# A change to a kernel

A Trainium2 kernel in raw Bass. Each change is traced through the code before it is run; then its result is given, and at the end why.

## The inputs

From the reference program:

~~~python
kernel_name = 'mk_conv_attn_hybrid_d4_conv_nchw256_r4_8990c9'
~~~

The reference program's inputs, by name, type and shape:

~~~text
x: float32 [32, 64, 16, 16]
L0_conv_dw0_w: float32 [64, 1, 3, 3]
L0_conv_dw0_s: float32 [64]
L0_conv_dw0_b: float32 [64]
L0_conv_f0_w1: float32 [128, 64, 1, 1]
L0_conv_f0_s1: float32 [128]
L0_conv_f0_b1: float32 [128]
L0_conv_f0_w2: float32 [64, 128, 1, 1]
L0_conv_f0_s2: float32 [64]
L0_conv_f0_b2: float32 [64]
L0_conv_wq: float32 [64, 64]
L0_conv_wkv: float32 [128, 64]
L0_conv_pos: float32 [1, 49, 64]
L0_conv_scale_p: float32 [1, 1, 64]
L0_conv_dwc_w: float32 [16, 1, 5, 5]
L0_conv_dwc_b: float32 [16]
L0_conv_proj_w: float32 [64, 64]
L0_conv_proj_b: float32 [64]
L0_conv_dw1_w: float32 [64, 1, 3, 3]
L0_conv_dw1_s: float32 [64]
L0_conv_dw1_b: float32 [64]
L0_conv_f1_w1: float32 [128, 64, 1, 1]
L0_conv_f1_s1: float32 [128]
L0_conv_f1_b1: float32 [128]
L0_conv_f1_w2: float32 [64, 128, 1, 1]
L0_conv_f1_s2: float32 [64]
L0_conv_f1_b2: float32 [64]
L1_conv_fc1_w: float32 [16, 64]
L1_conv_ln_g: float32 [16]
L1_conv_ln_b: float32 [16]
L1_conv_fc2_w: float32 [64, 16]
L1_conv_x_weight: float32 [1]
L2_attn_W_x: float32 [128, 64]
L2_attn_b_x: float32 [128]
L2_attn_W_slice: float32 [16, 16]
L2_attn_b_slice: float32 [16]
L2_attn_W_temp: float32 [1, 16]
L2_attn_b_temp: float32 [1]
L2_attn_W_out: float32 [64, 128]
L2_attn_b_out: float32 [64]
L2_ffn_U_i: float32 [64, 64]
L2_ffn_V_i: float32 [64, 64]
L2_ffn_b_i: float32 [64]
L2_ffn_U_f: float32 [64, 64]
L2_ffn_V_f: float32 [64, 64]
L2_ffn_b_f: float32 [64]
L2_ffn_U_c: float32 [64, 64]
L2_ffn_V_c: float32 [64, 64]
L2_ffn_b_c: float32 [64]
L2_ffn_U_o: float32 [64, 64]
L2_ffn_V_o: float32 [64, 64]
L2_ffn_b_o: float32 [64]
L3_attn_q_weight: float32 [64, 64]
L3_ffn_gate_w: float32 [64, 16]
L3_ffn_gate_b: float32 [16]
L3_ffn_w1: float32 [16, 64, 128]
L3_ffn_w2: float32 [16, 64, 128]
L3_ffn_w3: float32 [16, 128, 64]
~~~

## The kernel

This version passes the check below. Parts that the changes do not touch are left out, as marked.

~~~python
from contextlib import ExitStack
import numpy as np
import concourse.bass as bass
from concourse import mybir
ALU = mybir.AluOpType
ACT = mybir.ActivationFunctionType
AXX = mybir.AxisListType.X
F32 = mybir.dt.float32
F16 = mybir.dt.float16
BF16 = mybir.dt.bfloat16
P = 128
C = 64
B = 32
HB = B // 2
SIDE = 16
HW = SIDE * SIDE
COLS = HB * HW
TW = 512
TILES = COLS // TW
# ... lines 20 to 24 left out
HD = 16
# ... lines 26 to 58 left out
def tile_of(ap, t):
    return ap[:, bass.ds(t * TW, TW)]
# ... lines 61 to 76 left out
        def sb(name, shape, dt=F32):
            return c.enter_context(nc.sbuf_tensor(f"L{layer}_{name}", shape, dt))
        sem = c.enter_context(StageSemaphores(nc, f"L{layer}"))
        taps = sb("taps", [P, 9])
        diag = sb("diag", [P, len(PE_TAPS), P])
# ... lines 82 to 91 left out
        down_done, branch_ready, out_ready, stat_ready = (sem("down_done"), sem("branch_ready"),
                                                          sem("out_ready"), sem("stat_ready"))
        if layer == 0:
            scale_ready, weights_ready = sem("scale_ready"), sem("weights_ready")
# ... lines 96 to 276 left out
                dve.tensor_scalar(diag[:, n, :], p["ident"], taps[:, q:q + 1], None, ALU.mult)\
# ... lines 278 to 303 left out
def attention_stage(nc, m, x2):
# ... lines 305 to 313 left out
    with ExitStack() as c:
        def sb(name, shape, dt=F32):
            return c.enter_context(nc.sbuf_tensor(f"att_{name}", shape, dt))
        sem = c.enter_context(StageSemaphores(nc, "att"))
        sc, wq, wk, floor, pos, pad, xw, val = (m.att[n] for n in "sc wq wk floor pos pad xw val".split())
        bias, pad_norm = sb("bias", [P, 1]), sb("pad_norm", [P, 5, 2])
# ... lines 320 to 336 left out
        bank = m.bank
# ... lines 338 to 384 left out
        def _(pe):
# ... lines 386 to 435 left out
            def kv_mixed(G, j):
# ... lines 437 to 444 left out
                for a in range(2):
                    r = slice(SLOT * a, SLOT * (a + 1))
                    for h in range(2):
                        out = mixed_kv(j)[C * h:C * (h + 1), a * TW:a * TW + MW]
                        pe.matmul(out, kn[r, G % 2, j * P + C * h:j * P + C * (h + 1)],
                                  valm[r, j, h].rearrange("p w n -> p (w n)"), start=True, stop=False,
                                  skip_group_check=True)
                        mm = pe.matmul(out.rearrange("p (w n) -> p w n", w=W)[:, :, C:HC],
                                       pad[r, 4, C * h:C * (h + 1)],
                                       p["padind"][r, :].rearrange("p (w n) -> p w n", w=W), start=False, stop=True,
                                       skip_group_check=True)
# ... lines 456 to 536 left out
        def _(act):
# ... lines 538 to 571 left out
            def root(G):
                act.wait_ge(s["s2_ready"], G + 1)
                act.wait_ge(s["s6_ready"], G + 1)
                if G:
                    act.wait_ge(s["kn_ready"], G)
                act.activation(roots[:], norms[:], ACT.Sqrt).then_inc(s["root_ready"], 1)
# ... lines 578 to 589 left out
            def finish_run(r):
# ... lines 591 to 600 left out
                for j in range(n):
                    act.wait_ge(s["proj_done"], done + j + 1)
                    act.activation(proj[:, GU * j * P:GU * (j + 1) * P], bank[YT_BANK[j]][:], ACT.Identity,
                                   bias=bias[:, 0:1]).then_inc(s["proj_ready"], 1)
# ... lines 605 to 631 left out
        def _(dve):
            count = [0]
            def link(ins):
                count[0] += 1
                ins.then_inc(s["setup"], 1)
                dve.wait_ge(s["setup"], count[0])
# ... lines 638 to 677 left out
            def normalise(G):
# ... lines 679 to 683 left out
                dve.tensor_tensor(fk[:], roots[:, 0, 0:8], inverse[:, 0:8], ALU.mult).then_inc(s["inv_ready"], 1)
                dve.wait_ge(s["inv_ready"], 2 * G + 2)
                if G >= 2:
                    dve.wait_ge(s["kv_done"], kv_count(G - 1))
                dve.tensor_tensor(grouped(kn[:, G % 2]), grouped(cube[:, G % 2, 0]),
                                  fk[:].unsqueeze(2).broadcast_to([P, 8, C]), ALU.mult).then_inc(s["kn_ready"], 1)
# ... lines 690 to 708 left out
            def divide(G):
                dve.wait_ge(s["y_done"], kv_count(G + 1))
                ps = wide[3][:].rearrange("p (h n) -> p h n", h=2)[:, :, 0:GU * HC].rearrange(
# ... lines 712 to 716 left out
                dve.reciprocal(den[:, 1], den[:, 0]).then_inc(s["den_ready"], 1)
# ... lines 718 to 727 left out
            def add_conv(r):
# ... lines 729 to 731 left out
                for k in range(n):
                    dve.wait_ge(s["conv_done"], rounds_before(r) + k + 1)
                    y = ysum[:, 0:nu, :].rearrange("p u (h c) -> p (u h) c", h=2).rearrange(
                        "p g (d n) -> p d g n", d=HD)[:, per * k:per * (k + 1)]
# ... lines 736 to 753 left out
            mask_mixed(FULL, 0)
            cube_of(FULL + 1)
            mask_mixed(FULL, 1)
            sum2(FULL + 1)
            mask_mixed(FULL, 2)
            sum6(FULL + 1)
            mask_mixed(FULL, 3)
            normalise(FULL + 1)
            divide(FULL)
            for j in range(GU):
# ... lines 764 to 771 stand in the diff
        sem = c.enter_context(StageSemaphores(nc, "wh"))
# ... lines 773 to 889 stand in the diff
            def link(ins):
# ... lines 891 to 998 stand in the diff
    GROUPS = TILES // GT
    with ExitStack() as c:
        def sb(name, shape):
            return c.enter_context(nc.sbuf_tensor(f"{prefix}_{name}", shape, F32))
        sem = c.enter_context(StageSemaphores(nc, prefix))
        sq, dev = sb("sq", [P, GT, TW]), sb("dev", [P, 2, GT, TW])
        std, inv = sb("std", [P, GROUPS, P]), sb("inv", [P, GROUPS, P])
        s = {n: sem(n) for n in ("warm", "centred", "sq_ready", "copied", "var_done", "std_ready", "inv_ready",
                                 "spread_done", "xn_ready")}
        block = c.enter_context(nc.Block())
        bank = m.bank
        CENTRE = (0, 1)
        VAR = (2, 3)
        SPREAD = ((4, 5, 6, 7), (0, 1, 2, 3))
        @block.tensor
        def _(pe):
            def centre(t):
                if t >= 2:
                    pe.wait_ge(s["copied"], t - 1)
                pe.matmul(bank[CENTRE[t % 2]][:], p["center"], tile_of(m.xa, t), start=True, stop=True)\
                  .then_inc(s["centred"], 1)
            def variance(t):
                i, k = t // GT, t % GT
                pe.wait_ge(s["sq_ready"], t + 1)
                for q in range(4):
                    mm = pe.matmul(bank[VAR[i]][32 * q:32 * (q + 1), 0:P],
                                   p["var_rows"][:, 32 * k:32 * (k + 1)], sq[:, k, q * P:(q + 1) * P],
                                   start=(k == 0), stop=(k == GT - 1), skip_group_check=True)
                mm.then_inc(s["var_done"], 1)
            def spread(i):
                pe.wait_ge(s["inv_ready"], i + 1)
                if i:
                    pe.wait_ge(s["copied"], TILES)
                    pe.wait_ge(s["std_ready"], GROUPS)
                for k in range(GT):
                    for q in range(4):
                        r = slice(32 * q, 32 * (q + 1))
                        mm = pe.matmul(bank[SPREAD[i][q]][:, k * P:(k + 1) * P], p["spread"][r, k * P:(k + 1) * P],
                                       inv[r, i, :], start=True, stop=True)
                mm.then_inc(s["spread_done"], 1)
# ... lines 1039 to 1049 left out
        def _(act):
            act.activation(std[:, 0, 0:1], p["ident"][:, 0:1], ACT.Sqrt).then_inc(s["warm"], 1)
            act.wait_ge(s["warm"], 1)
            def root(i):
                act.wait_ge(s["var_done"], GT * (i + 1))
                act.activation(std[:, i, :], bank[VAR[i]][:, 0:P], ACT.Sqrt, bias=m.eps5[:, 0:1])\
                   .then_inc(s["std_ready"], 1)
            for t in range(TILES):
                act.wait_ge(s["copied"], t + 1)
                if t >= GT:
                    act.wait_ge(s["var_done"], t - GT + 1)
                act.activation(sq[:, t % GT, :], dev[:, t // GT, t % GT, :], ACT.Square).then_inc(s["sq_ready"], 1)
# ... lines 1062 to 1065 left out
        def _(dve):
            def copy(t):
                dve.wait_ge(s["centred"], t + 1)
                dve.tensor_copy(dev[:, t // GT, t % GT, :], bank[CENTRE[t % 2]][:]).then_inc(s["copied"], 1)
            def invert(i):
                dve.wait_ge(s["std_ready"], i + 1)
                dve.reciprocal(inv[:, i, :], std[:, i, :]).then_inc(s["inv_ready"], 1)
            def scale(i, chunks):
                dve.wait_ge(s["spread_done"], i + 1)
                dve.wait_ge(s["copied"], GT * (i + 1))
                for q in chunks:
                    dve.tensor_tensor(out_view(i, q), bank[SPREAD[i][q]].rearrange("p (k n) -> p k n", k=GT),
                                      dev[:, i, :, q * P:(q + 1) * P], ALU.mult).then_inc(s["xn_ready"], 1)
# ... lines 1079 to 1087 left out
def slice_attention_stage(nc, m):
    p = m.par
    LOG_NEG_LOG_EPS = float(np.log(-np.log(np.float32(1e-6)), dtype=np.float32))
    with ExitStack() as c:
        def sb(name, shape, dt=F32):
            return c.enter_context(nc.sbuf_tensor(f"sl_{name}", shape, dt))
# ... lines 1094 to 1096 left out
        inv, logit = sb("inv", [P, 2, TW]), sb("logit", [P, 2, TW])
# ... lines 1098 to 1110 left out
        bank = m.bank
        R = 2 * HEADS
        XP, XT, TM, LG, ET, GT, OB = bank[0], bank[1], bank[2], bank[3:5], bank[5], bank[6], bank[7]
        def run(engine, step, between=None):
# ... lines 1115 to 1127 left out
        def _(pe):
            def step(t, k, ahead, first, second, third):
# ... lines 1130 to 1141 left out
                def temperatures():
                    pe.wait_ge(s["xps_ready"], 2 * u + 3)
                    pe.wait_ge(s["iv_ready"], 2 * u + 1)
                    for h in range(2):
                        for q in range(4):
                            mm = pe.matmul(TM[32 * q:32 * (q + 1), 0:P], p["temp_rows"][:, 32 * h:32 * (h + 1)],
                                           xps[:, h, q * P:(q + 1) * P], start=(h == 0), stop=(h == 1),
                                           skip_group_check=True)
# ... lines 1150 to 1154 left out
                def spread(h):
                    pe.wait_ge(s["inv_temp"], u + 1)
                    if h:
                        pe.wait_ge(s["iv_ready"], 2 * u + 2)
                    for q in range(4):
                        mm = pe.matmul(TM[:, q * P:(q + 1) * P], p["temp_spread"][:, (4 * h + q) * P:(4 * h + q + 1) * P],
                                       temp[:], start=True, stop=True)
                    mm.then_inc(s["spread_done"], 1)
# ... lines 1163 to 1249 left out
        def _(dve):
# ... lines 1251 to 1257 left out
            def step(t, k, ahead, first, second, third):
                u = t + 1
                def tokens(h):
                    dve.wait_ge(s["gt_done"], u + 1)
                    dve.wait_ge(s["xpt_done"], 2 * u + h + 1)
                    dve.tensor_copy(xpt[:, 1 - k, :, h * P:(h + 1) * P], XT[:].rearrange("p (q n) -> p q n", q=4))\
                       .then_inc(s["xpt_ready"], 1)
# ... lines 1265 to 1310 left out
                if third:
                    dve.wait_ge(s["o_done"], t + 2)
                    xa = tile_of(m.xa, t - 1)
# ... lines 1314 to 1370 left out
        def _(pool):
# ... lines 1372 to 1381 left out
            for g, n in enumerate("gio"):
                half = 1.0 if n == "g" else 0.5
# ... lines 1384 to 1396 left out
def lstm_stage(nc, m, normed):
# ... lines 1398 to 1402 left out
    with ExitStack() as c:
        def sb(name, shape, dt=F32):
            return c.enter_context(nc.sbuf_tensor(f"ls_{name}", shape, dt))
        xn = m.xn_steps
# ... lines 1407 to 1410 left out
        sq, root, wide_root = sb("sq", [P, 2, 2 * P]), sb("root", [P, 3, 8]), sb("wide_root", [P, 2, 2 * P])
# ... lines 1412 to 1416 left out
        u, bias, vh, vl, h1, h2 = m.u, m.ls_bias, m.vh, m.vl, m.h1, m.h2
# ... lines 1418 to 1421 left out
        bank = m.bank
# ... lines 1423 to 1432 left out
        def spread(n):
            return bank[4 + 2 * n][:, 2 * P:4 * P]
# ... lines 1435 to 1615 left out
            act.sem_inc(s["q_ready"], 1)
# ... lines 1617 to 1735 left out
def sigmoid_attention_stage(nc, m):
    p = m.par
    with ExitStack() as c:
        def sb(name, shape, dt=F32):
            return c.enter_context(nc.sbuf_tensor(f"sg_{name}", shape, dt))
        sem = c.enter_context(StageSemaphores(nc, "sg"))
        x = m.xn.rearrange("p (t n) -> p t n", n=TW)
        qs = m.queries[:].rearrange("p (t n) -> p t n", n=TW)
        xn_bt = m.xn.rearrange("p (b t) -> p b t", b=HB)[:, :, HW - 16:HW]
        queries_bt = m.queries[:].rearrange("p (b t) -> p b t", b=HB)[:, :, HW - 16:HW]
        xt = sb("xt", [P, 2, TW])
# ... lines 1747 to 1753 left out
        bank = m.bank
        SB = (6, 7, 3, 2)
        @block.tensor
        def _(pe):
            def step(t, k, prepare, attend):
# ... lines 1759 to 1769 left out
                def values(b):
                    pe.wait_ge(s["att_ready"], 4 * t + 2 * b + 6)
                    for q in range(2):
                        for h in range(2):
                            mm = pe.matmul(bank[k][C * h:C * (h + 1), b * HW:(b + 1) * HW],
                                           xt[:, k, (2 * b + q) * P + C * h:(2 * b + q) * P + C * (h + 1)],
                                           att[:, 2 * b + h, q * HW:(q + 1) * HW], start=(q == 0), stop=(q == 1),
                                           skip_group_check=True)
# ... lines 1778 to 1819 left out
        def _(dve):
            dve.sem_inc(s["xt_ready"], 1)
            dve.sem_inc(s["out_ready"], 2)
            dve.wait_ge(s["q_done"], 1)
            dve.tensor_copy(queries_bt, bank[4][:, 0:2 * P].rearrange("p (b t) -> p b t", b=HB)).then_inc(s["q_ready"], 1)
            def step(t, k, prepare, attend):
# ... lines 1826 to 1829 left out
                    dve.tensor_copy(xt[:, 1 - k, :], bank[5][:]).then_inc(s["xt_ready"], 1)
                if attend:
                    dve.wait_ge(s["v_done"], 4 * t + 4 + 8)
                    xa = tile_of(m.xa, t)
                    dve.tensor_tensor(xa, bank[k][:], xa, ALU.add).then_inc(s["out_ready"], 1)
# ... lines 1835 to 1850 left out
            dve.tensor_scalar(wscale[:], top[:, 1:2], 2.0 ** 12, None, ALU.mult).then_inc(s["scale_ready"], 1)
# ... lines 1852 to 1854 left out
def route_stage(nc, m):
    p = m.par
    G = TILES * 4 * 2
    with ExitStack() as c:
        def sb(name, shape, dt=F32):
            return c.enter_context(nc.sbuf_tensor(f"ro_{name}", shape, dt))
# ... lines 1861 to 1871 left out
        bank = m.bank
# ... lines 1873 to 1921 left out
            def link(ins):
                count[0] += 1
                ins.then_inc(s["step"], 1)
                dve.wait_ge(s["step"], count[0])
# ... lines 1926 to 1954 left out
def expert_stage(nc, m):
    p = m.par
    GS = 4
    NG = TILES * E // GS
    GT = E // GS
    with ExitStack() as c:
        def sb(name, shape, dt=F32):
            return c.enter_context(nc.sbuf_tensor(f"ex_{name}", shape, dt))
# ... lines 1963 to 2053 left out
        def _(act):
            act.activation(gated[:, 0, 0:1], p["ident"][:, 0:1], ACT.Silu).then_inc(s["warm"], 1)
            act.wait_ge(s["warm"], 1)
            for n in range(TILES * E):
# ... lines 2058 to 2060 left out
                act.activation(gated[:, n % 2, :], pair_of_up(n // GS, 2 * (n % GS))[:], ACT.Silu,
                               scale=m.unscale[:, 0:1]).then_inc(s["gated_ready"], 1)
# ... lines 2063 to 2069 left out
        def _(dve):
            def hidden(n):
# ... lines 2072 to 2078 left out
                if n % E == E // 2 + 1 and t < TILES:
                    dve.wait_ge(s["xh_ready"], t)
                    dve.scalar_tensor_tensor(m.xl[:, t % 2], m.xn[:, t * TW:(t + 1) * TW], XSCALE, m.xh[:, t % 2],
                                             ALU.mult, ALU.subtract).then_inc(s["xl_ready"], 1)
            def weigh(G, r):
# ... lines 2084 to 2087 left out
                if r == 0:
                    dve.wait_ge(d_landed[G % GT], 32 * (t + 1))
# ... lines 2090 to 2109 left out
def build(nc, x, dram, out):
    m = Mem()
    m.x, m.dram, m.out = x, dram, out
    with ExitStack() as c:
        m.chunk = {n: c.enter_context(nc.sbuf_tensor(f"par_{n}", [P, widths(n)], F32)) for n in LAYOUT}
        m.xpad = c.enter_context(nc.sbuf_tensor("xpad", [P, (HB + 1) * PADI + 2 * PADW + 2], F32))
        m.xa = c.enter_context(nc.sbuf_tensor("xa", [P, COLS], F32))
        m.wide = [c.enter_context(nc.psum_tensor(f"wide{k}", [P, 2 * TW], F32)) for k in range(4)]
        m.bank = [m.wide[k // 2][:, k % 2 * TW:(k % 2 + 1) * TW] for k in range(8)]
# ... lines 2119 to 2123 left out
        m.eps5 = m.par["eps5"]
        with ExitStack() as a:
            m.att = {}
            for name, shape in (("sc", [4, P]), ("inv_sc", [P]), ("wq", [P]), ("wk", [P]), ("floor", [P]),
                                ("pos", [2, P]), ("pad", [5, P]), ("xw", [16, P]), ("val", [32, 2, C + NH])):
                m.att[name] = a.enter_context(nc.sbuf_tensor(f"att_{name}", [P] + shape, F32))
            conv_ffn_stage(nc, m, 0, m.xa)
            attention_stage(nc, m, m.xa)
        m.w12 = c.enter_context(nc.sbuf_tensor("w12", [P, 2 * E * HID], F32))
        m.w3 = c.enter_context(nc.sbuf_tensor("w3", [P, E * C], F32))
        m.stats = c.enter_context(nc.sbuf_tensor("stats", [P, HB, 6], F32))
# ... lines 2135 to 2144 stand in the diff
            setup[name] = c.enter_context(nc.sbuf_tensor(name, [P] + shape, dt))
        m.vtop, m.etop, m.vall, m.rscale = (setup[n] for n in "vtop etop vall rscale".split())
        order = list(LAYOUT["rest"])
        first = sum(LAYOUT["rest"][n] for n in order[:order.index("v_i")])
        m.recurrent = m.chunk["rest"][:, first:first + 3 * P]
        m.wtop = c.enter_context(nc.sbuf_tensor("wtop", [P, HW // 16], F32))
        m.wscale = c.enter_context(nc.sbuf_tensor("wscale", [P, 1], F32))
        m.unscale = c.enter_context(nc.sbuf_tensor("unscale", [P, 1], F32))
        m.wh, m.wl = (c.enter_context(nc.sbuf_tensor(n, [P, 2 * E * HID], F16)) for n in ("wh", "wl"))
        m.xh, m.xl = (c.enter_context(nc.sbuf_tensor(n, [P, 2, TW], F16)) for n in ("xh", "xl"))
        outer = c.enter_context(ExitStack())
        m.queries = outer.enter_context(nc.sbuf_tensor("queries", [P, COLS], F32))
        with ExitStack() as r:
# ... lines 2158 to 2161 left out
            m.u, m.vs, m.vh, m.vl, m.ls_bias = (setup[n] for n in "u vs vh vl ls_bias".split())
            m.terms, m.h1, m.h2 = (setup[n] for n in "terms h1 h2".split())
# ... lines 2164 to 2167 left out
            m.xn_steps = r.enter_context(nc.sbuf_tensor("xn_steps", [P, COLS], F32))
            lstm_stage(nc, m, m.xn.rearrange("p (b t) -> p b t", b=HB))
        sigmoid_attention_stage(nc, m)
        outer.close()
        m.route = nc.dram_tensor("route", (TILES, 2, E, TW), F32, kind="Internal").ap()
        layer_norm_stage(nc, m, "ln5", normed)
        route_stage(nc, m)
        expert_stage(nc, m)
def both(w, cols=None):
# ... lines 2177 to 2198 left out
def lay_out(v):
# ... lines 2200 to 2215 left out
    q["scale"] = rows(np.tile(v["L0_conv_scale_p"].reshape(C), 2))
# ... lines 2217 to 2256 left out
    half = (i[:, None] // C == np.arange(32)[None, :] % 2)
    tile = np.arange(32)[None, :] // 2
    q["var_rows"] = np.concatenate([(half & (tile == k)) / f(C) for k in range(4)], 1).astype(f)
    q["spread"] = np.tile(np.concatenate([(half & (tile == k)).T.astype(f) for k in range(4)], 1), (4, 1))
# ... lines 2261 to 2321 left out
~~~

## The check

Each version is built for the chip and then run in the instruction-level simulator with its race detector on. The run must end, and the outputs must be finite and agree with the reference within bounds. A version can fail by a data race, a semaphore race, a deadlock, NaN or inf, wrong values, a read of memory that it has not written, or a refusal by the build. The simulator fills memory that was never written with NaN and refuses most reads of bytes that still belong to an earlier tile. The race detector takes semaphore waits and drains, with what follows from them, as order. Queue order serves between TensorE's matmuls and transposes, except in the row-tile case below; on another engine it does not order a compute instruction's write after an earlier compute instruction's read, whatever the distance. It also counts as data races, when nothing orders them, two engines on one PSUM bank and 32-partition quadrant, reads included; two matmuls from different row tiles of one tiling mode into one bank and quadrant; and two Pool instructions in which different Q7 cores both read or both write the same 16 partitions, the cores being counted from each operand's start partition. A wait on an engine's compute instruction covers its earlier compute instructions. Most reads of SBUF or PSUM bytes last written under another tensor's name are refused, padding included.

## Change 1, to the kernel above

~~~diff
--- before.py
+++ after.py
@@ -764,8 +764,11 @@
                 mask_mixed(FULL + 1, j)
             divide(FULL + 1)
             add_conv(2)
-def whiten_stage(nc, m):
+def two_halves(v):
+    return v.rearrange("p (h n) -> p h n", h=2)
+def whiten_stage(nc, m, out_view):
     p = m.par
+    GT = 4
     with ExitStack() as c:
         def sb(name, shape, dt=F32):
             return c.enter_context(nc.sbuf_tensor(f"wh_{name}", shape, dt))
@@ -773,117 +776,185 @@
         mv = sb("mv", [P, HB, 2])
         st = sb("st", [P, 2, HB])
         gst = sb("gst", [P, 2, HB])
-        gvar, a, b, bc, xv, tmp = (sb(n, [P, HB]) for n in ("gvar", "a", "b", "bc", "xv", "tmp"))
+        gvar, a, b, bc, xv, tmp, square_a = (sb(n, [P, HB]) for n in ("gvar", "a", "b", "bc", "xv", "tmp", "square_a"))
         sums = sb("sums", [P, 4])
         scal = sb("scal", [P, 8])
         h = sb("h", [HB, 8, 2 * HD])
         hs = sb("hs", [HB, 4, 2])
         hT = sb("hT", [2 * HD, HB])
         gate = sb("gate", [P, HB])
-        xc = sb("xc", [P, 2, TW])
-        xt = sb("xt", [P, 2, TW])
-        zero = sb("zero", [P, P])
-        gram = sb("gram", [P, P])
-        half = sb("half", [P, C])
-        sigma = sb("sigma", [P, P])
-        pw = sb("pw", [P, 4, P])
-        wP = sb("wP", [P, P])
-        ga, gb = sb("ga", [P, HB]), sb("gb", [P, HB])
-        rest = sb("rest", [P, 4, TW])
-        names = ("dve_step act_step st_ready pair_done var_ready std_ready sums_ready fold_done mu_ready xm_done "
-                 "xv_ready fc1_done hvar_ready hstd_ready hrelu_ready turn_done ht_ready fc2_done sig_ready "
-                 "centre_ready xc_ready xt_done xt_ready gram_done tile_gram mask_ready folded trace_in trace_done "
-                 "sig_mat prod_done pw_ready wp_ready gate_ready x_ready rest_ready app_done out_ready "
-                 "scale_ready").split()
+        xt = sb("xt", [P, 4, TW])
+        gram = sb("gram", [P, C])
+        sigma, diag = sb("sigma", [P, P]), sb("diag", [P, P])
+        ps, qs = sb("ps", [P, 2, P]), sb("qs", [P, 2, P])
+        half_p, wP = sb("half_p", [P, P]), sb("wP", [P, P])
+        ga, gb, shift = sb("ga", [P, HB]), sb("gb", [P, HB]), sb("shift", [P, 1])
+        rest = sb("rest", [P, TILES, TW])
+        sq, dev = sb("sq", [P, GT, TW]), sb("dev", [P, TILES, TW])
+        std, inv = sb("std", [P, 2, P]), sb("inv", [P, 2, P])
+        names = ("dve_step st_ready pair_done var_ready std_ready sums_ready fold_done xv_ready fc1_done mu_ready "
+                 "xm_done hvar_ready hstd_ready hrelu_ready turn_done ht_ready fc2_done sig_ready scale_ready "
+                 "xc_ready xt_done xt_ready gram_done gram_copied folded trace_in trace_done p_ready pair_product "
+                 "q_ready cube_done wp_ready shift_done shift_ready gate_ready rest_ready app_done out_ready "
+                 "centred sq_ready copied var_done root_ready inv_ready spread_done xn_ready").split()
         s = {n: sem(n) for n in names}
         block = c.enter_context(nc.Block())
         bank = m.bank
+        SPREAD = ((6, 7, 6, 7), (0, 1, 2, 3))
         @block.tensor
         def _(pe):
-            pe.sem_inc(s["tile_gram"], 2)
-            pe.sem_inc(s["xt_done"], 2)
+            def tokens(t):
+                pe.wait_ge(s["xc_ready"], 2 * t + 2)
+                if t >= 4:
+                    pe.wait_ge(s["xt_ready"], t - 3)
+                for q in range(4):
+                    mm = pe.transpose(bank[t % 4][:, q * P:(q + 1) * P], tile_of(m.xn, t)[:, q * P:(q + 1) * P],
+                                      p["ident"])
+                mm.then_inc(s["xt_done"], 1)
+            def products(t):
+                pe.wait_ge(s["xt_ready"], t + 1)
+                for q in range(4):
+                    for n in range(2):
+                        o = xt[:, t % 4, q * P + C * n:q * P + C * (n + 1)]
+                        mm = pe.matmul(bank[7][C * n:C * (n + 1), 0:C], o, o, start=(t == 0 and q == 0),
+                                       stop=(t == TILES - 1 and q == 3), skip_group_check=True)
+                mm.then_inc(s["gram_done"], 1)
             pe.wait_ge(s["st_ready"], 1)
-            pe.matmul(bank[0][:, 0:2 * HB], p["pair"], st[:], start=True, stop=True).then_inc(s["pair_done"], 1)
+            pe.matmul(bank[4][:, 0:2 * HB], p["pair"], st[:], start=True, stop=True).then_inc(s["pair_done"], 1)
             pe.wait_ge(s["sums_ready"], 1)
-            pe.matmul(bank[1][:, 0:2], p["fold"], sums[:, 0:2], start=True, stop=True).then_inc(s["fold_done"], 1)
-            pe.matmul(bank[2][0:HB, 0:2 * HD], xv[:], p["fc1"], start=True, stop=True).then_inc(s["fc1_done"], 1)
+            pe.matmul(bank[4][:, 0:1], p["fold"], sums[:, 0:1], start=True, stop=True).then_inc(s["fold_done"], 1)
+            tokens(0)
+            tokens(1)
+            pe.wait_ge(s["xv_ready"], 1)
+            pe.matmul(bank[5][:, 0:1], p["fold"], sums[:, 1:2], start=True, stop=True).then_inc(s["fold_done"], 1)
+            pe.matmul(bank[6][0:HB, 0:2 * HD], xv[:], p["fc1"], start=True, stop=True).then_inc(s["fc1_done"], 1)
+            tokens(2)
+            tokens(3)
+            products(0)
+            products(1)
             pe.wait_ge(s["mu_ready"], 1)
-            pe.matmul(bank[3][:, 0:1], p["mean"], sums[:, 3:4], start=True, stop=True).then_inc(s["xm_done"], 1)
+            pe.matmul(bank[5][:, 0:1], p["mean"], sums[:, 3:4], start=True, stop=True).then_inc(s["xm_done"], 1)
+            tokens(4)
+            tokens(5)
+            products(2)
+            products(3)
+            tokens(6)
+            tokens(7)
+            products(4)
             pe.wait_ge(s["hrelu_ready"], 1)
-            pe.transpose(bank[2][0:2 * HD, 0:HB], h[:, 7, :], p["ident"][0:HB, 0:HB]).then_inc(s["turn_done"], 1)
+            pe.transpose(bank[6][0:2 * HD, 0:HB], h[:, 7, :], p["ident"][0:HB, 0:HB]).then_inc(s["turn_done"], 1)
+            products(5)
             pe.wait_ge(s["ht_ready"], 1)
-            pe.matmul(bank[4][:, 0:HB], p["fc2"][0:2 * HD, :], hT[:], start=True, stop=True)\
+            pe.matmul(bank[6][:, 0:HB], p["fc2"][0:2 * HD, :], hT[:], start=True, stop=True)\
               .then_inc(s["fc2_done"], 1)
-            pe.matmul(bank[7][:, 0:P], zero[:], zero[:], start=True, stop=False, skip_group_check=True)
-            with pe.Fori(0, TILES // 2) as i:
-                for k in range(2):
-                    t = 2 * i + k
-                    pe.wait_ge(s["xc_ready"], 2 * t + 2)
-                    pe.wait_ge(s["xt_ready"], t + 1)
-                    for q in range(4):
-                        mm = pe.transpose(bank[5 + k][:, q * P:(q + 1) * P], xc[:, k, q * P:(q + 1) * P], p["ident"])
-                    mm.then_inc(s["xt_done"], 1)
-                for k in range(2):
-                    t = 2 * i + k
-                    pe.wait_ge(s["xt_ready"], t + 3)
-                    for q in range(4):
-                        o = xt[:, k, q * P:(q + 1) * P]
-                        mm = pe.matmul(bank[7][:, 0:P], o, o, start=False, stop=False, skip_group_check=True)
-                    mm.then_inc(s["tile_gram"], 1)
-            pe.matmul(bank[7][:, 0:P], zero[:], zero[:], start=False, stop=True, skip_group_check=True)\
-              .then_inc(s["gram_done"], 1)
-            pe.wait_ge(s["mask_ready"], 1)
-            pe.matmul(bank[0][:, 0:P], p["fold"], gram[:], start=True, stop=True).then_inc(s["folded"], 1)
+            products(6)
+            products(7)
+            pe.wait_ge(s["gram_copied"], 1)
+            pe.matmul(bank[0][:, 0:C], p["fold"], gram[:], start=True, stop=True).then_inc(s["folded"], 1)
             pe.wait_ge(s["trace_in"], 1)
             pe.matmul(bank[1][:, 0:1], p["group16"], sums[:, 2:3], start=True, stop=True).then_inc(s["trace_done"], 1)
             for n in range(2):
-                pe.wait_ge(s["pw_ready"], 4 * n + 1)
-                pe.matmul(bank[2][:, 0:P], pw[:, 0, :], pw[:, 0, :], start=True, stop=True).then_inc(s["prod_done"], 1)
-                pe.wait_ge(s["pw_ready"], 4 * n + 2)
-                pe.matmul(bank[3][:, 0:P], pw[:, 1, :], pw[:, 0, :], start=True, stop=True).then_inc(s["prod_done"], 1)
-                pe.wait_ge(s["pw_ready"], 4 * n + 3)
-                pe.matmul(bank[4][:, 0:P], pw[:, 2, :], sigma[:], start=True, stop=True).then_inc(s["prod_done"], 1)
+                pe.wait_ge(s["p_ready"], n + 1)
+                pe.matmul(bank[2][:, 0:2 * P], ps[:, 0, :], ps[:].rearrange("p a n -> p (a n)"), start=True, stop=True)\
+                  .then_inc(s["pair_product"], 1)
+                pe.wait_ge(s["q_ready"], n + 1)
+                pe.matmul(bank[3][:, 0:P], qs[:, 0, :], qs[:, 1, :], start=True, stop=True).then_inc(s["cube_done"], 1)
+            def apply(t):
+                if t >= 2:
+                    pe.wait_ge(s["out_ready"], t - 1)
+                pe.matmul(bank[t % 2][:], wP[:], tile_of(m.xn, t), start=True, stop=True).then_inc(s["app_done"], 1)
+            def centre(t):
+                pe.wait_ge(s["out_ready"], t + 1)
+                if t >= 2:
+                    pe.wait_ge(s["copied"], t - 1)
+                pe.matmul(bank[2 + t % 2][:], p["center"], tile_of(m.xa, t), start=True, stop=True)\
+                  .then_inc(s["centred"], 1)
+            def variance(t):
+                i, k = t // GT, t % GT
+                pe.wait_ge(s["sq_ready"], t + 1)
+                for q in range(4):
+                    mm = pe.matmul(bank[4 + i][32 * q:32 * (q + 1), 0:P],
+                                   p["var_rows"][:, 32 * k:32 * (k + 1)], sq[:, k, q * P:(q + 1) * P],
+                                   start=(k == 0), stop=(k == GT - 1), skip_group_check=True)
+                mm.then_inc(s["var_done"], 1)
+            def spread(i, q):
+                if i == 0 and q >= 2:
+                    pe.wait_ge(s["xn_ready"], q - 1)
+                else:
+                    pe.wait_ge(s["inv_ready"], i + 1)
+                if i:
+                    pe.wait_ge(s["copied"], TILES)
+                r = slice(32 * q, 32 * (q + 1))
+                for k in range(GT):
+                    mm = pe.matmul(bank[SPREAD[i][q]][:, k * P:(k + 1) * P], p["spread"][r, k * P:(k + 1) * P],
+                                   inv[r, i, :], start=True, stop=True)
+                mm.then_inc(s["spread_done"], 1)
             pe.wait_ge(s["wp_ready"], 1)
-            with pe.Fori(0, TILES // 4) as i:
-                for k in range(4):
-                    t = 4 * i + k
-                    pe.wait_ge(s["x_ready"], 2 * t + 2)
-                    pe.wait_ge(s["out_ready"], t + 1)
-                    pe.matmul(bank[k + 1][:], wP[:], tile_of(m.xn, t), start=True, stop=True)\
-                      .then_inc(s["app_done"], 1)
+            pe.matmul(bank[4][:, 0:1], wP[:], scal[:, 2:3], start=True, stop=True).then_inc(s["shift_done"], 1)
+            apply(0)
+            apply(1)
+            for t in range(TILES):
+                centre(t)
+                if t + 2 < TILES:
+                    apply(t + 2)
+                if t == 0:
+                    pe.wait_ge(s["shift_ready"], 1)
+                if t:
+                    variance(t - 1)
+                if t == 5:
+                    spread(0, 0)
+                    spread(0, 1)
+            spread(0, 2)
+            variance(TILES - 1)
+            spread(0, 3)
+            for q in range(4):
+                spread(1, q)
         @block.scalar
         def _(act):
-            act.sem_inc(s["xt_ready"], 2)
+            def to_sbuf(t):
+                act.wait_ge(s["xt_done"], t + 1)
+                if t >= 4:
+                    act.wait_ge(s["gram_done"], t - 3)
+                act.activation(xt[:, t % 4, :], bank[t % 4][:], ACT.Copy).then_inc(s["xt_ready"], 1)
+            def square(t):
+                act.wait_ge(s["centred"], t + 1)
+                if t >= GT:
+                    act.wait_ge(s["var_done"], t - GT + 1)
+                act.activation(sq[:, t % GT, :], bank[2 + t % 2][:], ACT.Square).then_inc(s["sq_ready"], 1)
+            def copy(t):
+                act.activation(dev[:, t, :], bank[2 + t % 2][:], ACT.Copy).then_inc(s["copied"], 1)
+            def root(i):
+                act.wait_ge(s["var_done"], GT * (i + 1))
+                act.activation(std[:, i, :], bank[4 + i][:, 0:P], ACT.Sqrt, bias=m.eps5[:, 0:1])\
+                   .then_inc(s["root_ready"], 1)
             act.wait_ge(s["var_ready"], 1)
             act.activation(a[:], gvar[:], ACT.Sqrt).then_inc(s["std_ready"], 1)
+            to_sbuf(0)
+            to_sbuf(1)
+            to_sbuf(2)
+            to_sbuf(3)
             act.wait_ge(s["xm_done"], 1)
-            act.activation(scal[:, 0:1], bank[3][:, 0:1], ACT.Sqrt).then_inc(s["scale_ready"], 1)
+            act.activation(scal[:, 0:1], bank[5][:, 0:1], ACT.Sqrt).then_inc(s["scale_ready"], 1)
+            to_sbuf(4)
             act.wait_ge(s["hvar_ready"], 1)
             act.activation(hs[:, 2, :], hs[:, 1, :], ACT.Sqrt).then_inc(s["hstd_ready"], 1)
+            to_sbuf(5)
+            to_sbuf(6)
+            to_sbuf(7)
             act.activation(scal[:, 1:2], p["x_weight"], ACT.Sigmoid).then_inc(s["sig_ready"], 1)
             act.wait_ge(s["fc2_done"], 1)
-            act.activation(gate[:], bank[4][:, 0:HB], ACT.Sigmoid).then_inc(s["sig_ready"], 1)
-            with act.Fori(0, TILES // 2) as i:
-                for k in range(2):
-                    t = 2 * i + k
-                    act.wait_ge(s["xt_done"], t + 3)
-                    act.wait_ge(s["tile_gram"], t + 1)
-                    act.activation(xt[:, k, :], bank[5 + k][:], ACT.Copy).then_inc(s["xt_ready"], 1)
-            with act.Fori(0, HB // 4) as i:
-                for k in range(4):
-                    n = 4 * i + k
-                    act.activation(m.xn[:, bass.ds(n * HW, HW)], m.xa[:, bass.ds(n * HW, HW)], ACT.Identity,
-                                   scale=a[:, bass.ds(n, 1)], bias=b[:, bass.ds(n, 1)]).then_inc(s["x_ready"], 1)
+            act.activation(gate[:], bank[6][:, 0:HB], ACT.Sigmoid).then_inc(s["sig_ready"], 1)
             act.wait_ge(s["gate_ready"], 1)
-            with act.Fori(0, TILES // 4) as i:
-                for k in range(4):
-                    t = 4 * i + k
-                    act.wait_ge(s["out_ready"], t + 1)
-                    for q in range(2):
-                        n = 2 * t + q
-                        act.activation(rest[:, k, q * HW:(q + 1) * HW], m.xa[:, bass.ds(n * HW, HW)], ACT.Identity,
-                                       scale=ga[:, bass.ds(n, 1)], bias=gb[:, bass.ds(n, 1)])\
-                           .then_inc(s["rest_ready"], 1)
+            for n in range(HB):
+                act.activation(rest[:, n // 2, (n % 2) * HW:(n % 2 + 1) * HW], m.xa[:, n * HW:(n + 1) * HW], ACT.Identity,
+                               scale=ga[:, n:n + 1], bias=gb[:, n:n + 1]).then_inc(s["rest_ready"], 1)
+            act.activation(hs[:, 0, :], hs[:, 1, :], ACT.Sqrt).then_inc(s["hstd_ready"], 1)
+            for t in range(TILES):
+                square(t)
+                copy(t)
+                if t == GT:
+                    root(0)
+            root(1)
         @block.vector
         def _(dve):
             count = [0]
@@ -891,108 +962,132 @@
                 count[0] += 1
                 ins.then_inc(s["dve_step"], 1)
                 dve.wait_ge(s["dve_step"], count[0])
-            dve.sem_inc(s["out_ready"], 4)
+            def two(v):
+                return v.rearrange("p (h j) -> p h j", h=2)
+            def over16(v):
+                return v.unsqueeze(2).broadcast_to([HB, 2, HD])
+            def centred(t):
+                for q in range(2):
+                    n = 2 * t + q
+                    dve.tensor_scalar(m.xn[:, n * HW:(n + 1) * HW], m.xa[:, n * HW:(n + 1) * HW], a[:, n:n + 1],
+                                      bc[:, n:n + 1], ALU.mult, ALU.add).then_inc(s["xc_ready"], 1)
             for n in range(HB):
                 ins = dve.bn_aggr(mv[:, n, :], m.stats[:, n, :])
             link(ins)
             mean_c, var_c = mv[:, :, 0], mv[:, :, 1]
-            dve.memset(zero[:], 0.0)
-            link(dve.tensor_copy(st[:, 0, :], mean_c))
+            dve.tensor_copy(st[:, 0, :], mean_c)
             link(dve.tensor_tensor(tmp[:], mean_c, mean_c, ALU.mult))
             dve.tensor_tensor(st[:, 1, :], tmp[:], var_c, ALU.add).then_inc(s["st_ready"], 1)
             dve.wait_ge(s["pair_done"], 1)
-            link(dve.tensor_copy(gst[:].rearrange("p a b -> p (a b)"), bank[0][:, 0:2 * HB]))
+            link(dve.tensor_copy(gst[:].rearrange("p a b -> p (a b)"), bank[4][:, 0:2 * HB]))
             link(dve.tensor_tensor(tmp[:], gst[:, 0, :], gst[:, 0, :], ALU.mult))
             link(dve.tensor_tensor(gvar[:], gst[:, 1, :], tmp[:], ALU.subtract))
-            link(dve.tensor_scalar(gvar[:], gvar[:], 0.0, None, ALU.max))
-            dve.tensor_scalar(gvar[:], gvar[:], 1e-5, None, ALU.add).then_inc(s["var_ready"], 1)
+            dve.tensor_scalar(gvar[:], gvar[:], 0.0, 1e-5, ALU.max, ALU.add).then_inc(s["var_ready"], 1)
             dve.wait_ge(s["std_ready"], 1)
             link(dve.reciprocal(a[:], a[:]))
+            dve.tensor_tensor(tmp[:], a[:], mean_c, ALU.mult)
             link(dve.scalar_tensor_tensor(b[:], gst[:, 0, :], -1.0, a[:], ALU.mult, ALU.mult))
-            link(dve.tensor_tensor(tmp[:], a[:], a[:], ALU.mult))
-            link(dve.scalar_tensor_tensor(xv[:], tmp[:], float(HW) / (HW - 1), var_c, ALU.mult, ALU.mult))
-            link(dve.tensor_tensor(tmp[:], a[:], mean_c, ALU.mult))
             link(dve.tensor_tensor(tmp[:], tmp[:], b[:], ALU.add))
-            link(dve.tensor_reduce(sums[:, 0:1], tmp[:], AXX, ALU.add))
-            dve.tensor_reduce(sums[:, 1:2], xv[:], AXX, ALU.add).then_inc(s["sums_ready"], 1)
+            dve.tensor_reduce(sums[:, 0:1], tmp[:], AXX, ALU.add).then_inc(s["sums_ready"], 1)
+            link(dve.tensor_tensor(square_a[:], a[:], a[:], ALU.mult))
             dve.wait_ge(s["fold_done"], 1)
-            link(dve.tensor_scalar(scal[:, 2:3], bank[1][:, 0:1], 1.0 / B, None, ALU.mult))
-            dve.tensor_scalar(sums[:, 3:4], bank[1][:, 1:2], 1.0 / B, None, ALU.mult).then_inc(s["mu_ready"], 1)
-            dve.tensor_scalar(bc[:], b[:], scal[:, 2:3], None, ALU.subtract).then_inc(s["centre_ready"], 1)
-            def two(v):
-                return v.rearrange("p (h j) -> p h j", h=2)
-            def over16(v):
-                return v.unsqueeze(2).broadcast_to([HB, 2, HD])
+            link(dve.tensor_scalar(scal[:, 2:3], bank[4][:, 0:1], 1.0 / B, None, ALU.mult))
+            link(dve.tensor_scalar(bc[:], b[:], scal[:, 2:3], None, ALU.subtract))
+            centred(0)
+            centred(1)
+            link(dve.scalar_tensor_tensor(xv[:], square_a[:], float(HW) / (HW - 1), var_c, ALU.mult, ALU.mult))
+            dve.tensor_reduce(sums[:, 1:2], xv[:], AXX, ALU.add).then_inc(s["xv_ready"], 1)
+            centred(2)
+            centred(3)
+            dve.wait_ge(s["fold_done"], 2)
+            dve.tensor_scalar(sums[:, 3:4], bank[5][:, 0:1], 1.0 / B, None, ALU.mult).then_inc(s["mu_ready"], 1)
             dve.wait_ge(s["fc1_done"], 1)
-            link(dve.tensor_copy(h[:, 0, :], bank[2][0:HB, 0:2 * HD]))
+            link(dve.tensor_copy(h[:, 0, :], bank[6][0:HB, 0:2 * HD]))
             link(dve.tensor_reduce(hs[:, 0, :], two(h[:, 0, :]), AXX, ALU.add))
+            centred(4)
             link(dve.tensor_scalar(hs[:, 0, :], hs[:, 0, :], 1.0 / HD, None, ALU.mult))
             link(dve.tensor_tensor(two(h[:, 1, :]), two(h[:, 0, :]), over16(hs[:, 0, :]), ALU.subtract))
             link(dve.tensor_tensor(h[:, 2, :], h[:, 1, :], h[:, 1, :], ALU.mult))
             link(dve.tensor_reduce(hs[:, 1, :], two(h[:, 2, :]), AXX, ALU.add))
             dve.tensor_scalar(hs[:, 1, :], hs[:, 1, :], 1.0 / HD, 1e-5, ALU.mult, ALU.add).then_inc(s["hvar_ready"], 1)
+            centred(5)
+            centred(6)
             dve.wait_ge(s["hstd_ready"], 1)
             link(dve.reciprocal(hs[:, 3, :], hs[:, 2, :]))
             link(dve.tensor_tensor(two(h[:, 3, :]), two(h[:, 1, :]), over16(hs[:, 3, :]), ALU.mult))
             link(dve.tensor_tensor(h[:, 4, :], h[:, 3, :], p["ln_g"][0:HB, :], ALU.mult))
             link(dve.tensor_tensor(h[:, 5, :], h[:, 4, :], p["ln_b"][0:HB, :], ALU.add))
             dve.tensor_scalar(h[:, 7, :], h[:, 5, :], 0.0, None, ALU.max).then_inc(s["hrelu_ready"], 1)
+            centred(7)
             dve.wait_ge(s["turn_done"], 1)
-            dve.tensor_copy(hT[:], bank[2][0:2 * HD, 0:HB]).then_inc(s["ht_ready"], 1)
-            dve.wait_ge(s["centre_ready"], 1)
-            with dve.Fori(0, TILES // 2) as i:
-                for k in range(2):
-                    t = 2 * i + k
-                    dve.wait_ge(s["xt_done"], t + 1)
-                    for q in range(2):
-                        n = 2 * t + q
-                        dve.tensor_scalar(xc[:, k, q * HW:(q + 1) * HW], m.xa[:, bass.ds(n * HW, HW)],
-                                          a[:, bass.ds(n, 1)], bc[:, bass.ds(n, 1)], ALU.mult, ALU.add)\
-                           .then_inc(s["xc_ready"], 1)
+            dve.tensor_copy(hT[:], bank[6][0:2 * HD, 0:HB]).then_inc(s["ht_ready"], 1)
             dve.wait_ge(s["scale_ready"], 1)
             link(dve.reciprocal(scal[:, 3:4], scal[:, 0:1]))
-            dve.wait_ge(s["sig_ready"], 2)
-            link(dve.tensor_scalar(scal[:, 4:5], scal[:, 1:2], -1.0, 1.0, ALU.mult, ALU.add))
-            link(dve.tensor_tensor(scal[:, 5:6], scal[:, 4:5], scal[:, 3:4], ALU.mult))
-            link(dve.tensor_scalar(gate[:], gate[:], scal[:, 5:6], None, ALU.mult))
-            link(dve.tensor_tensor(ga[:], gate[:], a[:], ALU.mult))
-            link(dve.tensor_scalar(ga[:], ga[:], 1.0, None, ALU.add))
-            dve.tensor_tensor(gb[:], gate[:], b[:], ALU.mult).then_inc(s["gate_ready"], 1)
-            dve.wait_ge(s["gram_done"], 1)
-            dve.tensor_tensor(gram[:], bank[7][:, 0:P], p["group16"], ALU.mult).then_inc(s["mask_ready"], 1)
+            def weights_of_gate():
+                dve.wait_ge(s["sig_ready"], 2)
+                link(dve.tensor_scalar(scal[:, 4:5], scal[:, 1:2], -1.0, 1.0, ALU.mult, ALU.add))
+                link(dve.tensor_tensor(scal[:, 5:6], scal[:, 4:5], scal[:, 3:4], ALU.mult))
+                link(dve.tensor_scalar(gate[:], gate[:], scal[:, 5:6], None, ALU.mult))
+                dve.tensor_tensor(gb[:], gate[:], b[:], ALU.mult)
+                link(dve.tensor_tensor(ga[:], gate[:], a[:], ALU.mult))
+                dve.tensor_scalar(ga[:], ga[:], 1.0, None, ALU.add).then_inc(s["gate_ready"], 1)
+            dve.wait_ge(s["gram_done"], TILES)
+            dve.tensor_copy(gram[:], bank[7][:, 0:C]).then_inc(s["gram_copied"], 1)
             dve.wait_ge(s["folded"], 1)
-            link(dve.tensor_copy(pw[:, 3, :], bank[0][:, 0:P]))
-            link(dve.tensor_tensor(half[:], pw[:, 3, 0:C], pw[:, 3, C:P], ALU.add))
-            link(dve.tensor_tensor(sigma[:].rearrange("p (h n) -> p h n", h=2),
-                                   half[:].unsqueeze(1).broadcast_to([P, 2, C]),
-                                   p["group16"].rearrange("p (h n) -> p h n", h=2), ALU.mult))
-            link(dve.tensor_scalar(sigma[:], sigma[:], 1e-5, None, ALU.mult))
+            link(dve.scalar_tensor_tensor(two_halves(sigma[:]), bank[0][:, 0:C].unsqueeze(1).broadcast_to([P, 2, C]),
+                                          1e-5, two_halves(p["group16"]), ALU.mult, ALU.mult))
             link(dve.scalar_tensor_tensor(sigma[:], p["ident"], 1.0 / (B * HW), sigma[:], ALU.mult, ALU.add))
-            link(dve.tensor_tensor(pw[:, 3, :], sigma[:], p["ident"], ALU.mult))
-            dve.tensor_reduce(sums[:, 2:3], pw[:, 3, :], AXX, ALU.add).then_inc(s["trace_in"], 1)
+            link(dve.tensor_tensor(diag[:], sigma[:], p["ident"], ALU.mult))
+            dve.tensor_reduce(sums[:, 2:3], diag[:], AXX, ALU.add).then_inc(s["trace_in"], 1)
             dve.wait_ge(s["trace_done"], 1)
             link(dve.reciprocal(scal[:, 6:7], bank[1][:, 0:1]))
-            link(dve.tensor_scalar(sigma[:], sigma[:], scal[:, 6:7], None, ALU.mult))
-            link(dve.tensor_scalar(pw[:, 3, :], sigma[:], 1.5, None, ALU.mult))
-            dve.scalar_tensor_tensor(pw[:, 0, :], p["ident"], -0.5, pw[:, 3, :], ALU.mult, ALU.add)\
-               .then_inc(s["pw_ready"], 1)
+            link(dve.tensor_scalar(ps[:, 1, :], sigma[:], scal[:, 6:7], 1.5, ALU.mult, ALU.mult))
+            dve.scalar_tensor_tensor(ps[:, 0, :], p["ident"], -0.5, ps[:, 1, :], ALU.mult, ALU.add)\
+               .then_inc(s["p_ready"], 1)
+            weights_of_gate()
             for n in range(2):
-                dve.wait_ge(s["prod_done"], 3 * n + 1)
-                dve.tensor_copy(pw[:, 1, :], bank[2][:, 0:P]).then_inc(s["pw_ready"], 1)
-                dve.wait_ge(s["prod_done"], 3 * n + 2)
-                dve.tensor_copy(pw[:, 2, :], bank[3][:, 0:P]).then_inc(s["pw_ready"], 1)
-                dve.wait_ge(s["prod_done"], 3 * n + 3)
-                link(dve.tensor_scalar(pw[:, 3, :], bank[4][:, 0:P], 1.5, None, ALU.mult))
-                link(dve.scalar_tensor_tensor(pw[:, 0, :], pw[:, 0, :], -0.5, pw[:, 3, :], ALU.mult, ALU.add))
-                dve.sem_inc(s["pw_ready"], 2)
-            dve.tensor_scalar(wP[:], pw[:, 0, :], scal[:, 1:2], None, ALU.mult).then_inc(s["wp_ready"], 1)
-            with dve.Fori(0, TILES // 4) as i:
-                for k in range(4):
-                    t = 4 * i + k
-                    dve.wait_ge(s["app_done"], t + 1)
-                    dve.wait_ge(s["rest_ready"], 2 * t + 2)
-                    dve.tensor_tensor(tile_of(m.xa, t), bank[k + 1][:], rest[:, k, :], ALU.add)\
-                       .then_inc(s["out_ready"], 1)
+                dve.wait_ge(s["p_ready"], n + 1)
+                link(dve.tensor_scalar(half_p[:], ps[:, 0, :], -0.5, None, ALU.mult))
+                if n:
+                    link(dve.tensor_scalar(half_p[:], half_p[:], scal[:, 1:2], None, ALU.mult))
+                dve.wait_ge(s["pair_product"], n + 1)
+                dve.tensor_copy(qs[:].rearrange("p a n -> p (a n)"), bank[2][:, 0:2 * P]).then_inc(s["q_ready"], 1)
+                dve.wait_ge(s["cube_done"], n + 1)
+                if n:
+                    dve.scalar_tensor_tensor(wP[:], bank[3][:, 0:P], scal[:, 1:2], half_p[:], ALU.mult, ALU.add)\
+                       .then_inc(s["wp_ready"], 1)
+                else:
+                    dve.tensor_tensor(ps[:, 0, :], bank[3][:, 0:P], half_p[:], ALU.add).then_inc(s["p_ready"], 1)
+            def add(t):
+                dve.wait_ge(s["app_done"], t + 1)
+                dve.wait_ge(s["rest_ready"], 2 * t + 2)
+                dve.scalar_tensor_tensor(tile_of(m.xa, t), bank[t % 2][:], shift[:, 0:1], rest[:, t, :], ALU.add, ALU.add)\
+                   .then_inc(s["out_ready"], 1)
+            def invert(i):
+                dve.wait_ge(s["root_ready"], i + 1)
+                dve.reciprocal(inv[:, i, :], std[:, i, :]).then_inc(s["inv_ready"], 1)
+            def scale(i, q):
+                dve.wait_ge(s["spread_done"], 4 * i + q + 1)
+                if i == 0 and q == 0:
+                    dve.wait_ge(s["copied"], GT)
+                if i and q == 0:
+                    dve.wait_ge(s["copied"], TILES)
+                dve.tensor_tensor(out_view(i, q), bank[SPREAD[i][q]].rearrange("p (k n) -> p k n", k=GT),
+                                  dev[:, GT * i:GT * (i + 1), q * P:(q + 1) * P], ALU.mult).then_inc(s["xn_ready"], 1)
+            dve.wait_ge(s["shift_done"], 1)
+            dve.tensor_copy(shift[:], bank[4][:, 0:1]).then_inc(s["shift_ready"], 1)
+            dve.wait_ge(s["shift_ready"], 1)
+            for t in range(TILES - 1):
+                add(t)
+            invert(0)
+            add(TILES - 1)
+            scale(0, 0)
+            scale(0, 1)
+            scale(0, 2)
+            scale(0, 3)
+            invert(1)
+            for q in range(4):
+                scale(1, q)
 def layer_norm_stage(nc, m, prefix, out_view):
     p = m.par
     GT = 4
@@ -2135,10 +2230,9 @@
         setup = {}
         conv_ffn_stage(nc, m, 1, m.xa, m.stats)
         m.xn = m.xpad[:, 0:COLS]
-        whiten_stage(nc, m)
         def normed(i, q):
             return m.xn.rearrange("p (k n) -> p k n", n=TW)[:, 4 * i:4 * i + 4, q * P:(q + 1) * P]
-        layer_norm_stage(nc, m, "ln2", normed)
+        whiten_stage(nc, m, normed)
         CH = 8 * HB
         m.vrow = nc.dram_tensor("vrow", (1, P), F32, kind="Internal").ap()
         for name, shape, dt in (("vtop", [1], F32), ("etop", [1], F32), ("vall", [P], F32), ("rscale", [3], F32)):
~~~

### Trace

1. The diff, hunk by hunk.
- Signature: `two_halves` added, `whiten_stage` takes `out_view`, `GT = 4`.
- Buffers: new `square_a, diag, ps, qs, half_p, shift, sq, dev, std, inv`; `xt` [P,4,TW], `rest` [P,8,TW], `gram` [P,C]; `xc, zero, half, pw` removed; new semaphore list.
- TensorE: `tokens` (banks 0-3), `products` (bank 7), small matmuls in banks 4-6, Newton steps in banks 2, 3, then `apply` (0, 1), `centre` (2, 3), `variance` (4, 5), `spread` (6, 7, 6, 7 then 0-3).
- ScalarE: `to_sbuf`, `rest`, a dummy Sqrt into `hs[:,0]`, `square`, `copy`, `root`.
- VectorE: statistics reordered, `centred` writes `m.xn`, `weights_of_gate`, `add`, `invert`, `scale`.
- `build`: the `ln2` stage is folded in.

2. Space. Bytes per partition in the stage: xt 8192, rest 16384, sq 8192, dev 16384, std and inv 2048, gram 256, sigma, diag, half_p, wP 2048, ps and qs 2048, h 1024, small tiles about 1100. That is about 57 KiB. The stage runs before `wh`, `wl`, `queries` and `xn_steps` are allocated. The widths of `par_*`, `w12` and `w3` are left out, so no total can be formed.

3. VectorE opening. `tensor_copy(st[:,0])` lost its link, but `st_ready` rides on a later instruction, and a wait covers earlier ones. The write `tmp = a*mean_c` follows the read of `tmp` in the linked `gvar` subtract, so it is ordered. The `b` link covers it before `tmp += b`. `reduce(sums[:,0:1], tmp)` follows that link, and `tmp` is not written again. `square_a` is linked before `xv` reads it.

4. Bank 4. The pair matmul writes it and VectorE copies it (linked). The fold matmul waits on `sums_ready`, a later VectorE instruction. VectorE reads `bank[4][:,0:1]` after `fold_done` 1. The shift matmul waits on `wp_ready`. `variance(0)` is issued at t=1, after `shift_ready` was waited at t=0. Closed.

5. Bank 5. The second fold waits `xv_ready`, which covers `xv` for fc1 as well. VectorE reads it after `fold_done` 2 and raises `mu_ready`. The mean matmul waits on that, and ScalarE reads after `xm_done`. `variance(4)` needs `sq_ready` 5, a later ScalarE instruction, which closes the overwrite.

6. Bank 6. fc1, then the VectorE copy (linked), the transpose after `hrelu_ready`, the copy `hT`, fc2 after `ht_ready`, and the ScalarE sigmoid after `fc2_done`. `spread(0,0)` waits `inv_ready` 1, which follows `root_ready`, later on ScalarE than the sigmoid. Ordered.

7. Can the first half deadlock? `tokens(4)` needs `xc_ready` 10: `centred(4)` follows `fold_done` 2 and `fc1_done`, both earlier on TensorE. `tokens(5)` and `tokens(6)` need `centred(5)`, `centred(6)`, placed before the `hstd_ready` wait. `tokens(7)` needs `xc_ready` 16. That needs `hstd_ready`, whose Sqrt sits behind `to_sbuf(4)`: `xt_done` 5 and `gram_done` 1, both issued before `tokens(7)`. `products(4)` needs `to_sbuf(4)` only. `to_sbuf(7)` needs `xt_done` 8 and `gram_done` 4. `products(5..7)` need `xt_ready` 6 to 8, and all three copies precede the `fc2_done` wait. No cycle.

8. Ring reuse. `tokens(t)` for t=4 overwrites bank 0 after `xt_ready` 1, and for t=7 bank 3 after `xt_ready` 4. `to_sbuf(4)` overwrites `xt[:,0]` after `gram_done` 1. In bank 7, n=0 writes partitions 0-63 and n=1 writes 64-127, each with `start` on its first matmul. The Trainium skill, PSUM — Partial Sum Buffer, states that groups in different quadrants of a bank are independent. The fold into bank 0 and the trace into bank 1 follow `products(7)`, which waited `xt_ready` 8.

9. Newton steps. Pair product n=1 overwrites bank 2 after `p_ready` 2, later on VectorE than the `qs` copy. `qs` is rewritten after `pair_product` 2, which covers cube 0. `ps[:,0]` is rewritten after `cube_done` 1 and after the linked `half_p` read. The cube n=1 waits `q_ready` 2, past the bank 3 read. `half_p` at n=1 follows the `p_ready` 2 wait. Values: qs = (P², PS') with S' = 1.5·sigma, so the cube is 1.5·P³·sigma, and the result 1.5·P³·sigma − 0.5·P matches the removed lines.

10. Values elsewhere. The old gram masked, folded, and added halves, which gives G0+G1 under the group mask. The new fold of `gram` gives the same sum, with the mask applied in `sigma`. `xn` now holds a·x+b−mu, and `shift` = wPᵀ·mu restores the offset, `scal[:,2:3]` being folded over both halves. `gb` is unlinked, but `gate_ready` comes later and covers it.

11. Dummy Sqrt. It writes `hs[:,0]`, whose VectorE reads were linked before `gate_ready`. It reads `hs[:,1]`, written under `hvar_ready`. It raises `hstd_ready` to 2 only after `gate_ready`, which follows the wait for 1, so that wait has one source. `scal` columns 0 and 1 (ScalarE) and 2 to 6 (VectorE) are disjoint bytes.

12. `add(t)` overwrites `xa` tile t. ScalarE's reads end at `rest_ready` 2t+2. VectorE's own `centred` reads are covered by later links. `apply(2)` waits `out_ready` 1 for bank 0. `centre(0)` into bank 2 follows `out_ready` 1, past the `qs` copy. `centre(t)` waits `copied` t−1, which covers `square(t−2)` too. `square` and `copy` are reads on one engine, and `copy` stands behind the `centred` wait. `square(4)` waits `var_done` 1 before reusing `sq[:,0]`.

13. Can the second half deadlock? `root(0)` follows `copy(4)` and needs `var_done` 4, issued at t=4. At t=5, `spread(0,0)` needs `invert(0)`, behind `add(6)`, which needs `app_done` 7 = `apply(6)`, issued at t=4. `apply(7)` is issued at t=5 before the spreads, so `add(7)` proceeds, and `centre(7)` finds `out_ready` 8. `scale(0,0)` needs `spread_done` 1 and `copied` 4. `spread(0,2)` needs `xn_ready` 1 and `spread(0,3)` needs 2. No cycle.

14. Two row tiles into one bank? `spread(0,0)` (rows 0-31) goes to bank 6 and `spread(0,1)` to bank 7, whose gram writes were closed by `gram_copied`. `spread(0,2)` reuses bank 6 after `xn_ready` 1, which follows `spread_done` 1. `spread(0,3)` reuses bank 7 after `xn_ready` 2. `spread(1,0)` and `spread(1,1)` hit banks 0, 1, last read by `add(6)`, `add(7)`, ordered by `centre(7)`'s `out_ready` 8. Banks 2, 3 are closed by `copied` 8. `root(0)` reads bank 4 while `variance(4..7)` write bank 5.

15. `scale` overwrites `m.xn`. `scale(0,0)` writes tiles 0-3, read by `apply(0..3)`; `add(7)` waited `app_done` 8 beforehand. `dev` tiles 0-3 are covered by `copied` 4 and tiles 4-7 by `copied` 8. Each VectorE instruction takes one PSUM tensor input. `centred` writes `xpad` bytes as the removed ScalarE lines did; the order against the previous stage lies in lines left out.

16. Weighing. No race, cycle or value fault follows from the printed lines. The riskiest new access is the reuse of banks 6 and 7 by a different row tile in `spread(0,2)` and `spread(0,3)`, closed by `pe.wait_ge(s["xn_ready"], q - 1)`. The unformed space total and the longer semaphore list remain the residual risk. The forecast is a pass.

Verdict before the run: it passes the check (chance of passing: 77 in 100).

### Result

The version passed the check. It also gave the right result on a Trainium2 chip.

## Why change 1 passed

A near version failed with a data race:

~~~text
PsumBankConflict: PSUM bank conflict (core 0): Activation READ(wide1) and the earlier DVE READ(wide1) both use PSUM bank 2, partitions 0-31, and nothing orders them: the earlier instruction is DVE instruction #383 and engine Activation is only synchronized with DVE instructions through #381.
Prior Instruction I-3117 : DVE TensorCopy wait:S[wh_centred]>=1 out=[dt.float32@wh_dev_set:[[4096, 128], [1, 512]]] in=[dt.float32@wide1_set:[[1024, 128], [1, 512]]]  update:S[wh_copied]++1
[cut]
~~~

From that version to this one:

~~~diff
--- before.py
+++ after.py
@@ -868,5 +868,4 @@
                 if t >= 2:
                     pe.wait_ge(s["copied"], t - 1)
-                    pe.wait_ge(s["sq_ready"], t - 1)
                 pe.matmul(bank[2 + t % 2][:], p["center"], tile_of(m.xa, t), start=True, stop=True)\
                   .then_inc(s["centred"], 1)
@@ -923,4 +922,6 @@
                     act.wait_ge(s["var_done"], t - GT + 1)
                 act.activation(sq[:, t % GT, :], bank[2 + t % 2][:], ACT.Square).then_inc(s["sq_ready"], 1)
+            def copy(t):
+                act.activation(dev[:, t, :], bank[2 + t % 2][:], ACT.Copy).then_inc(s["copied"], 1)
             def root(i):
                 act.wait_ge(s["var_done"], GT * (i + 1))
@@ -951,4 +952,5 @@
             for t in range(TILES):
                 square(t)
+                copy(t)
                 if t == GT:
                     root(0)
@@ -1062,7 +1064,4 @@
                 dve.scalar_tensor_tensor(tile_of(m.xa, t), bank[t % 2][:], shift[:, 0:1], rest[:, t, :], ALU.add, ALU.add)\
                    .then_inc(s["out_ready"], 1)
-            def copy(t):
-                dve.wait_ge(s["centred"], t + 1)
-                dve.tensor_copy(dev[:, t, :], bank[2 + t % 2][:]).then_inc(s["copied"], 1)
             def invert(i):
                 dve.wait_ge(s["root_ready"], i + 1)
@@ -1079,17 +1078,11 @@
             dve.tensor_copy(shift[:], bank[4][:, 0:1]).then_inc(s["shift_ready"], 1)
             dve.wait_ge(s["shift_ready"], 1)
-            add(0)
-            add(1)
-            for t in range(TILES):
-                if t == 5:
-                    invert(0)
-                if t == 7:
-                    scale(0, 2)
-                copy(t)
-                if t + 2 < TILES:
-                    add(t + 2)
-                if t == 5:
-                    scale(0, 0)
-                    scale(0, 1)
+            for t in range(TILES - 1):
+                add(t)
+            invert(0)
+            add(TILES - 1)
+            scale(0, 0)
+            scale(0, 1)
+            scale(0, 2)
             scale(0, 3)
             invert(1)
~~~

The weak point is PSUM banks 2 and 3 after `centre(t)`: the centred tile has two readers, the Square into `sq` and the copy into `dev`. The rule comes from the message and from the Trainium skill, PSUM — Partial Sum Buffer: two engines may not touch one bank and 32-partition quadrant unordered, reads included.

In the near version both readers were released by `centred` t+1, on different engines, and neither waited on the other. The message's I-3117 is `dve.tensor_copy(dev[:, t, :], bank[2 + t % 2][:])` at t=0 (`wh_centred>=1`, bank 2, the lower half of `wide1`). The line of the Activation instruction is cut from the message, but it can only be `square(0)`: the `to_sbuf` reads of bank 2 come before `centre(0)`, and `square(2)` stands behind `centre(2)`, which waited `copied` 1. The extra `pe.wait_ge(s["sq_ready"], t - 1)` guarded only TensorE's overwrite, not the two readers. No chip run of that version is shown; the skill page measured this pairing as `PSUM_COLLISION` with wrong data.

The passing version issues `act.activation(dev[:, t, :], bank[2 + t % 2][:], ACT.Copy)` right after `square(t)`, so ScalarE alone reads the bank. Then `pe.wait_ge(s["copied"], t - 1)` covers both reads of tile t−2, and the `sq_ready` wait can go.

The same VectorE copy stands in `layer_norm_stage`. There it is the bank's sole reader, because Square reads `dev` in SBUF after `act.wait_ge(s["copied"], t + 1)`.

The trace in hindsight. The forecast was right. Step 12 decided it: "`square` and `copy` are reads on one engine", with `copied` t−1 covering `square(t−2)`. Step 16 ranked the row-tile reuse of banks 6 and 7 as riskiest; that closure holds, but the near version broke at banks 2 and 3.

Step 2 is false in "small tiles about 1100": they sum to 1172 bytes, which makes the stage 57,748 bytes, 56.4 KiB rather than "about 57 KiB".

Step 10 rested on the left-out definitions of `fold` and `group16`, step 15 on the left-out order against the previous stage. The result settles both, along with the space total and the longer semaphore list.

To carry over. When a fused stage points a second reader at a matmul's PSUM bank, list every reader of that bank by engine. Two engines released by the same producer semaphore are not ordered with each other, and unordered reads of one bank and quadrant collide.
